# A change to a kernel

A Trainium2 kernel in raw Bass. Each change is traced through the code before it is run; then its result is given, and at the end why.

## The inputs

From the reference program:

~~~python
kernel_name = 'mk_decoder_postln_d4_seqx_r8_cb5e9e'
~~~

The reference program's inputs, by name, type and shape:

~~~text
x: float32 [32, 128, 128]
ctx_768: float32 [32, 77, 96]
mask_BxS_bf1: bool [32, 128]
mask_BxS2_bf1: bool [32, 77]
L0_attn_W_Q: float32 [32, 128, 32]
L0_attn_W_K: float32 [32, 128, 32]
L0_attn_W_V: float32 [256, 128, 1]
L0_attn_W_O: float32 [256, 1, 128]
L0_attn_b_Q: float32 [32, 32]
L0_attn_b_K: float32 [32, 32]
L0_attn_b_V: float32 [256, 1]
L0_attn_virtual_k: float32 [16, 32, 32]
L0_attn_virtual_v: float32 [16, 256, 1]
L0_xattn_Wq: float32 [128, 512]
L0_xattn_Wk: float32 [96, 512]
L0_xattn_Wv: float32 [96, 512]
L0_xattn_Wo: float32 [512, 128]
L0_xattn_bo: float32 [128]
L0_ffn_norm_scale: float32 [128]
L0_ffn_gate_w: float32 [128, 8]
L0_ffn_gate_b: float32 [8]
L0_ffn_mlp1_w: float32 [8, 128, 512]
L0_ffn_mlp1_b: float32 [8, 512]
L0_ffn_mlp2_w: float32 [8, 256, 128]
L0_ffn_mlp2_b: float32 [8, 128]
L1_attn_Wq: float32 [128, 128]
L1_attn_bq: float32 [128]
L1_attn_Wk: float32 [128, 128]
L1_attn_bk: float32 [128]
L1_attn_Wv: float32 [128, 128]
L1_attn_bv: float32 [128]
L1_attn_Wo: float32 [128, 128]
L1_attn_bo: float32 [128]
L1_xattn_w_q: float32 [128, 128]
L1_xattn_b_q: float32 [128]
L1_xattn_w_k: float32 [96, 128]
L1_xattn_b_k: float32 [128]
L1_xattn_w_v: float32 [96, 128]
L1_xattn_b_v: float32 [128]
L1_xattn_w_o: float32 [128, 128]
L1_xattn_b_o: float32 [128]
L1_ffn_router_w: float32 [128, 8]
L1_ffn_w1: float32 [8, 128, 128]
L1_ffn_w2: float32 [8, 128, 128]
L1_ffn_shared_gate_up: float32 [128, 256]
L1_ffn_shared_down: float32 [128, 128]
L1_ffn_shared_gate_w: float32 [128, 1]
L2_attn_Wq: float32 [128, 1024]
L2_attn_Wk: float32 [128, 1024]
L2_attn_Wv: float32 [128, 1024]
L2_attn_Wg: float32 [128, 1024]
L2_attn_bg: float32 [1024]
L2_attn_Wo: float32 [1024, 128]
L2_attn_ln1_w: float32 [128]
L2_attn_ln1_b: float32 [128]
L2_attn_ln2_w: float32 [128]
L2_attn_ln2_b: float32 [128]
L2_attn_W1: float32 [128, 512]
L2_attn_b1: float32 [512]
L2_attn_W2: float32 [512, 128]
L2_attn_b2: float32 [128]
L2_xattn_Wq: float32 [128, 128]
L2_xattn_Wk: float32 [96, 128]
L2_xattn_Wv: float32 [96, 128]
L2_xattn_W_film_in: float32 [128, 256]
L2_xattn_b_film_in: float32 [256]
L2_xattn_W_film_out: float32 [128, 256]
L2_xattn_b_film_out: float32 [256]
L2_xattn_g_norm_in: float32 [128]
L2_xattn_b_norm_in: float32 [128]
L2_xattn_g_norm_out: float32 [128]
L2_xattn_b_norm_out: float32 [128]
L2_xattn_g_ffn: float32 [128]
L2_xattn_b_ffn: float32 [128]
L2_xattn_W1: float32 [128, 512]
L2_xattn_b1: float32 [512]
L2_xattn_W2: float32 [512, 128]
L2_xattn_b2: float32 [128]
L2_xattn_log_dt: float32 [128]
L2_xattn_A_re: float32 [128, 64]
L2_xattn_A_im: float32 [128, 64]
L2_xattn_C_re: float32 [128, 64]
L2_xattn_C_im: float32 [128, 64]
L2_xattn_D_skip: float32 [128]
L2_xattn_mod_gate: float32 []
L2_ffn_Wg: float32 [128, 8]
L2_ffn_W1: float32 [8, 128, 512]
L2_ffn_b1: float32 [8, 512]
L2_ffn_W2: float32 [8, 512, 128]
L2_ffn_b2: float32 [8, 128]
L3_attn_Wq: float32 [128, 128]
L3_attn_bq: float32 [128]
L3_attn_Wk: float32 [128, 128]
L3_attn_bk: float32 [128]
L3_attn_Wv: float32 [128, 128]
L3_attn_bv: float32 [128]
L3_xattn_Wq: float32 [128, 128]
L3_xattn_bq: float32 [128]
L3_xattn_Wk: float32 [128, 96]
L3_xattn_bk: float32 [128]
L3_xattn_Wv: float32 [128, 96]
L3_xattn_bv: float32 [128]
L3_xattn_Wo: float32 [128, 128]
L3_xattn_bo: float32 [128]
L3_ffn_scale: float32 [128]
L3_ffn_centroids: float32 [8, 128]
L3_ffn_up_w: float32 [8, 128, 512]
L3_ffn_down_w: float32 [8, 256, 128]
~~~

## The kernel

This version passes the check below. Parts that the changes do not touch are left out, as marked.

~~~python
import math
from collections import namedtuple
from contextlib import ExitStack, contextmanager
import concourse.bass as bass
from concourse import mybir
ACT = mybir.ActivationFunctionType
ALU = mybir.AluOpType
AXX = mybir.AxisListType.X
F32 = mybir.dt.float32
U8 = mybir.dt.uint8
B_ALL = 32
P = 128
NB = 8
GB = 4
NG = NB // GB
GT = GB * P
L = 77
# ... lines 18 to 21 left out
def sublayer(nc, names):
    with ExitStack() as ctx:
        sems = {}
        nums = []
        for n in names.split():
            h = ctx.enter_context(nc.semaphore(f"{n}_{nc.next_id()}"))
            sems[n] = h
            nums.append(h.num)
        yield namedtuple("Semaphores", sems)(**sems), ctx
        nums.sort()
        first = prev = nums[0]
        for v in nums[1:] + [None]:
            if v is None or v != prev + 1:
                nc.gpsimd.sem_clear(range(first, prev + 1))
                first = v
            prev = v
        nc.all_engine_barrier()
def bc(ap, shape):
    return ap.broadcast_to(shape)
def pe_transpose4(nc, tiles, bank, ident):
    for j, t in enumerate(tiles):
        ins = nc.tensor.transpose(bank[:, j * P:(j + 1) * P], t, ident)
    return ins
def dve_ln_stats(nc, dve, E, s, k, src):
    st, mv = E.ln_stats[k % 2], E.ln_mv[k % 2]
    for b in range(GB):
        ins = nc.vector.bn_stats(st[:, b, :], src[:, b, :])
    ins.then_inc(s.ln_stats, 1)
    dve.wait_ge(s.ln_stats, k + 1)
    for b in range(GB):
        ins = nc.vector.bn_aggr(mv[:, b, :], st[:, b, :])
    ins.then_inc(s.ln_var, 1)
def dve_ln_apply(nc, dve, E, s, k, src, dst, scale=None, shift=None):
    mv, rstd = E.ln_mv[k % 2], E.ln_rstd[k % 2]
    dve.wait_ge(s.ln_std, k + 1)
    nc.vector.reciprocal(rstd[:], E.ln_std[k % 2][:]).then_inc(s.ln_rstd, 1)
    dve.wait_ge(s.ln_rstd, k + 1)
    for b in range(GB):
        ins = nc.vector.tensor_scalar(dst[:, b, :], src[:, b, :], mv[:, b, 0:1], rstd[:, b:b + 1],
                                      ALU.subtract, ALU.mult)
    if scale is not None:
        ins.then_inc(s.ln_core, 1)
        dve.wait_ge(s.ln_core, 2 * k + 1)
        ins = nc.vector.tensor_tensor(dst, dst, bc(scale.unsqueeze(1), [P, GB, P]), ALU.mult)
        ins.then_inc(s.ln_core, 1)
        dve.wait_ge(s.ln_core, 2 * k + 2)
        ins = nc.vector.tensor_tensor(dst, dst, bc(shift.unsqueeze(1), [P, GB, P]), ALU.add)
    return ins
def dve_layernorm(nc, dve, E, s, k, src, dst, scale=None, shift=None):
    dve_ln_stats(nc, dve, E, s, k, src)
    return dve_ln_apply(nc, dve, E, s, k, src, dst, scale, shift)
def act_table(nc, E, func):
    nc.scalar.activation(E.act_warm[:], E.eps5[:], func)
def act_layernorm(nc, act, E, s, k):
# ... lines 76 to 81 stand in the diff
def alloc_common(nc, ctx, E):
    def t(n, s, d=F32):
        return ctx.enter_context(nc.sbuf_tensor(n, s, d))
    E.x = t("x_res", [P, NB, P]); E.r = t("r_res", [P, NB, P]); E.xt = t("x_T", [P, NB * P]); E.ctxT = t("ctx_T", [DC, NB, L])
    E.vmask8 = t("vmask8", [P, NB, L], U8); E.tmask8 = t("tmask8", [P, NB], U8)
    E.act_warm = t("act_warm", [P, 1])
    E.ln_stats = [t(f"ln_stats{i}", [P, GB, 6]) for i in range(2)]
    E.ln_mv = [t(f"ln_mv{i}", [P, GB, 2]) for i in range(2)]
    E.ln_std = [t(f"ln_std{i}", [P, GB]) for i in range(2)]
    E.ln_rstd = [t(f"ln_rstd{i}", [P, GB]) for i in range(2)]
    E.ps = ctx.enter_context(nc.psum_tensor("banks", [P, 8, 512], F32))
    def scratch(c):
        return lambda n, s: c.enter_context(nc.sbuf_tensor(f"{n}_{nc.next_id()}", s, F32))
    E.scratch = scratch
def l0_attn(nc, E):
    W, PS = E.w, E.ps
    H, D, DV, VK = 32, 32, 8, 16
    K = P + VK
    NJ = H * D // P
    NR = H // 8
    N = NB * NR
    PB = 2
    NP = NB // PB
    PTOK = PB * P
# ... lines 106 to 108 left out
    S = P + DV
    SCALE = float(D) ** -0.5
    with sublayer(nc, "xt_ps xt u_ps rotB rot v vz kz kb_even kb_odd vp s_ps ms mx nx ex rz nm pt_ps pt zt_ps zt o_ps res" + LN) as (s, ctx):
        sb = E.scratch(ctx)
        QT = sb("QT", [P, 2, NJ, PTOK]); KT = sb("KT", [P, 2, NJ, PB, P]); KB = sb("KB", [P, 2, NJ // 2, 4, P])
        RA = sb("RA", [P, 2, PTOK]); RB = sb("RB", [P, 2, PTOK])
        VA = sb("VA", [P, 2, PB, H * DV]); VP = sb("VP", [P, 2, 16 * S])
        SM = sb("SM", [P, 3, 8, K]); SV = sb("SV", [P, 2, 8, VK]); MX = sb("MX", [P, 2, 8]); NX = sb("NX", [P, 2, 8])
        SU = sb("SU", [P, 2, 8]); RZ = sb("RZ", [P, 2, 8])
        PT = sb("PT", [P, 2, 9, P]); ZT = sb("ZT", [P, 2, P])
        R = E.r
# ... lines 120 to 129 left out
        with nc.Block() as block:
            @block.tensor
            def _(pe):
                for g in range(NG):
                    pe_transpose4(nc, [E.x[:, g * GB + b, :] for b in range(GB)], PS[:, 6 + g, :], E.ident).then_inc(s.xt_ps, 1)
                def produce(p, u):
                    k = NPROD * p + u
                    bank = PS[:, 2 + k % 2, :]
# ... lines 138 to 149 left out
                def scores(n):
                    p, t, r = n // NPR, n // NR, n % NR
                    b = t % PB
                    pe.wait_ge(s.rot, NU * p + NJ + (2 * r + 2 if b == 0 else NJ))
                    if n % 2 == 0:
                        pe.wait_ge(kb(n // 2), 64 * (n // 4 + 1))
                    if n >= 1:
                        pe.wait_ge(s.ms, n)
                    for jj in range(2):
                        j = 2 * r + jj
                        nc.tensor.matmul(PS[:, jj, :], QT[:, p % 2, j, b * P:(b + 1) * P],
                                         KB[:, n // 2 % 2, j % 4].rearrange("p i k -> p (i k)"), start=True, stop=True)
                    if n == 0:
                        pe.wait_ge(s.xt, NG)
                    if n % NR == NR - 1 and t:
                        pe.wait_ge(s.res, t)
                    for jj in range(2):
                        j = 2 * r + jj
                        ins = nc.tensor.matmul(PS[:, 7, jj * 64:(jj + 1) * 64], QT[:, p % 2, j, b * P:(b + 1) * P], W.vk[:, j, :], start=True, stop=True)
                    ins.then_inc(s.s_ps, 1)
                def mix(n, between):
                    r, p = n % NR, n % 2
                    z = PS[:, 6, 0:P]
                    half = lambda c: [nc.tensor.matmul(z, VP[:, n // 2 % 2, (8 * p + h) * P:(8 * p + h + 1) * P], PT[:, p, h, :],
                                                       start=p == 0 and h == 0, stop=False) for h in range(4 * c, 4 * c + 4)]
                    pe.wait_ge(s.nm, n + 1)
                    for c in range(3):
                        if c == 2:
                            for p_, u in between:
                                produce(p_, u)
                        k = 3 * n + c
                        if k >= 2:
                            pe.wait_ge(s.pt, k - 1)
                        if c < 2:
                            for i in range(4):
                                ins = nc.tensor.transpose(PS[:, 4 + k % 2, i * P:(i + 1) * P], SM[:, n % 3, 4 * c + i, 0:P], E.ident)
                        else:
                            if p == 0:
                                pe.wait_ge(s.vp, n // 2 + 1)
                                if n >= 2:
                                    pe.wait_ge(s.zt, n // 2)
                            half(0)
                            ins = nc.tensor.transpose(PS[:, 4 + k % 2, 0:P], SV[:, p].rearrange("p h k -> p (h k)"), E.ident)
                        ins.then_inc(s.pt_ps, 1)
                    pe.wait_ge(s.pt, 3 * n + 2)
                    half(1)
                    pe.wait_ge(s.pt, 3 * n + 3)
                    nc.tensor.matmul(z, W.vv[:, r, :], PT[:, p, 8, :], start=False, stop=p == 1).then_inc(s.zt_ps, 1)
                def project(t):
                    pe.wait_ge(s.zt, 2 * t + 2)
                    if t < NB - 1:
                        pe.wait_ge(s.ms, NR * (t + 1) + 3)
                    for c in range(2):
                        ins = nc.tensor.matmul(PS[:, 7, 256:256 + P], ZT[:, c, :], W.wo[:, c, :], start=c == 0, stop=c == 1)
                    ins.then_inc(s.o_ps, 1)
# ... lines 205 to 230 left out
            def _(act):
# ... lines 232 to 235 left out
                def values(m):
                    t = m // 2
                    act.wait_ge(s.v, t // PB + 1)
                    nc.scalar.copy(VP[:, m % 2].rearrange("k (h s) -> k h s", s=S)[:, :, 0:DV],
                                   VA[:, t // PB % 2, t % PB, (m % 2) * P:(m % 2 + 1) * P].rearrange("k (h d) -> k h d", d=DV)).then_inc(s.vp, 1)
# ... lines 241 to 248 left out
                for e in range(N + 3):
# ... lines 250 to 264 left out
                    if e < N:
# ... lines 266 to 268 left out
                        for h in range(8):
                            ins = nc.scalar.activation(SM[:, e % 3, h, :], SM[:, e % 3, h, :], ACT.Exp, scale=SCALE,
                                                       bias=NX[:, e % 2, h:h + 1], accum_out=SU[:, e % 2, h:h + 1])
# ... lines 272 to 305 left out
            def _(dve):
                def read(p, u):
                    k = NPROD * p + u
                    bank = PS[:, 2 + k % 2, :]
# ... lines 310 to 325 left out
                def reciprocal(n):
                    dve.wait_ge(s.ex, n + 1)
                    if n >= 2:
                        dve.wait_ge(s.nm, n - 1)
                    nc.vector.reciprocal(RZ[:, n % 2, :], SU[:, n % 2, :]).then_inc(s.rz, 1)
# ... lines 331 to 368 left out
def l0_xattn(nc, E, prefetch=()):
    W, PS = E.w, E.ps
    H, D = 8, 64
    NJ = H * D // P
    CG = GB * L
# ... lines 374 to 376 left out
    with sublayer(nc, "xt_ps xt u_ps ua ud vz pz rb s_ps mx sub ex sm rz nm pt_ps pt zt_ps zt o_ps res w_ld" + LN) as (s, ctx):
        sb = E.scratch(ctx)
        QT = sb("QT", [P, NJ, NB * P]); KT = sb("KT", [P, NJ, NB, 2, L]); VA = sb("VA", [P, NB, H * D])
        MX = sb("MX", [P, 2, H]); SM = sb("SM", [P, 3, H, L]); SU = sb("SU", [P, 2, H]); RZ = sb("RZ", [P, 2, H])
        PT = sb("PT", [P, 2, H, P]); ZT = sb("ZT", [P, 2, NJ * P])
        XB = E.r
# ... lines 383 to 397 left out
        with nc.Block() as block:
# ... lines 399 to 405 left out
            def _(pe):
# ... lines 407 to 422 left out
                def scores(t):
                    if t >= 2:
                        pe.wait_ge(s.sub, t - 1)
                    for j in range(NJ):
                        ins = nc.tensor.matmul(PS[:, 2 * (t % 2) + j // 2, j % 2 * 2 * L:(j % 2 + 1) * 2 * L], QT[:, j, t * P:(t + 1) * P],
                                               KT[:, j, t].rearrange("p o l -> p (o l)"), start=True, stop=True)
                    ins.then_inc(s.s_ps, 1)
# ... lines 430 to 438 left out
                def mix(t):
                    if t >= 1:
                        pe.wait_ge(s.zt, t)
                    for a in range(2):
                        pe.wait_ge(s.pt, 2 * t + a + 1)
                        for h in range(4 * a, 4 * a + 4):
                            ins = nc.tensor.matmul(PS[h % 2 * D:(h % 2 + 1) * D, 6, h // 2 * P:(h // 2 + 1) * P], VA[:, t, h * D:(h + 1) * D],
                                                   PT[:, t % 2, h, :], start=True, stop=True)
                    ins.then_inc(s.zt_ps, 1)
                def project(t):
                    pe.wait_ge(s.zt, t + 1)
                    if t >= 1:
                        pe.wait_ge(s.res, t)
                    for j in range(NJ):
                        ins = nc.tensor.matmul(PS[:, 7, 0:P], ZT[:, t % 2, j * P:(j + 1) * P], W.wo[:, j, :], start=j == 0, stop=j == NJ - 1)
                    ins.then_inc(s.o_ps, 1)
# ... lines 455 to 547 left out
def moe(nc, E, kind, coming=(), store=None):
    W, PS = E.w, E.ps
# ... lines 550 to 565 left out
    with sublayer(nc, "rm_stats rm_var rm_m2 rm_ms rm_std rm_rstd tn xt_ps xt cn cn_ps cn_row lg_ps lg m8 m8m rep sel sub ex "
                      "selx den rden wt wt_ps wtT_ps wtT b2_ps acc0 accb b1 "
                      "xo c_ld st h_ps act_done dve_h glu sig gs gl2 lin hid y_ps acc res" + LN) as (s, ctx):
        sb = E.scratch(ctx)
        TN = sb("TN", [P, NB, P]) if rms else None
# ... lines 571 to 577 left out
        R = sb("R", [P, NB, P])
        CN = sb("CN", [P, NE]); CNR = sb("CNR", [P, NE]); HALF = sb("HALF", [P, P]) if kind == "gated" else None
        b1p = sb("b1p", [P, NE, 2]) if kind == "swiglu" else None
        src = TN if rms else E.x
        with nc.Block() as block:
# ... lines 583 to 681 left out
            def _(act):
# ... lines 683 to 689 left out
                for u, (e, g) in enumerate(units):
# ... lines 691 to 698 left out
                    if kind == "gelu":
                        for j in range(4):
                            act.wait_ge(s.h_ps, first[u] + j + 1)
                            ins = nc.scalar.activation(HT[:, u % 2, j, :], PS[:, (first[u] + j) % 4, :], ACT.Gelu,
                                                       bias=W.b1[:, e, j:j + 1]).then_inc(s.act_done, 1)
# ... lines 704 to 740 left out
            def _(dve):
                if rms:
                    for g in range(NG):
                        st, mv = E.ln_stats[g], E.ln_mv[g]
# ... lines 745 to 901 left out
def l1_attn(nc, E):
    W, PS = E.w, E.ps
    H, D = 16, 8
    with sublayer(nc, "xt_ps xt qk_ps v_ps neg pos ex q v kv_ps kvm ks kvd n_ps den rz zn zt_ps zt o_ps rb res" + LN) as (s, ctx):
        sb = E.scratch(ctx)
        NEGP = sb("NEG", [P, 2 * NG, GT]); Q = sb("Q", [P, 2 * NG, GT])
        V = sb("V", [P, NB, P + 1])
        KVD = sb("KVD", [P, 2, P + H]); KS = sb("KS", [P, NB]); DEN = sb("DEN", [P, 2, H]); RZ = sb("RZ", [P, 2, H])
        ZN = sb("ZN", [P, 2, P]); ZT = sb("ZT", [P, 2, P]); R = E.r
        with nc.Block() as block:
            @block.tensor
            def _(pe):
# ... lines 914 to 940 left out
                def project(t):
                    pe.wait_ge(s.zn, t + 1)
                    if t >= 2:
                        pe.wait_ge(s.res, t - 1)
                    else:
                        pe.wait_ge(s.q, 2 * NG)
                    nc.tensor.transpose(PS[:, 4 + t % 2, 0:P], ZN[:, t % 2, :], E.ident).then_inc(s.zt_ps, 1)
                    pe.wait_ge(s.zt, t + 1)
                    o = PS[:, 4 + t % 2, P:2 * P]
                    nc.tensor.matmul(o, ZT[:, t % 2, :], W.wo, start=True, stop=True).then_inc(s.o_ps, 1)
# ... lines 951 to 958 left out
            def _(act):
                for g in range(NG):
                    act.wait_ge(s.xt_ps, g + 1)
                    nc.scalar.copy(E.xt[:, g * GT:(g + 1) * GT], PS[:, g, :]).then_inc(s.xt, 1)
                for c in range(2 * NG):
                    act.wait_ge(s.neg, c + 1)
                    nc.scalar.activation(NEGP[:, c, :], NEGP[:, c, :], ACT.Exp).then_inc(s.ex, 1)
                act_table(nc, E, ACT.Sqrt)
                for t in range(NB):
                    act.wait_ge(s.zt_ps, t + 1)
                    nc.scalar.copy(ZT[:, t % 2, :], PS[:, 4 + t % 2, 0:P]).then_inc(s.zt, 1)
# ... lines 970 to 973 left out
            def _(pool):
                nc.gpsimd.memset(V[:, :, P:P + 1], 1.0)
                nc.gpsimd.tensor_tensor(R[:], E.x[:], bc(W.bo.unsqueeze(1), [P, NB, P]), ALU.add).then_inc(s.rb, 1)
                for c in range(2 * NG):
                    pool.wait_ge(s.ex, c + 1)
                    pool.wait_ge(s.pos, c + 1)
                    nc.gpsimd.tensor_tensor(Q[:, c, :], Q[:, c, :], NEGP[:, c, :], ALU.add).then_inc(s.q, 1)
            @block.vector
            def _(dve):
                for c in range(2 * NG):
# ... lines 984 to 986 left out
                    nc.vector.tensor_scalar(Q[:, c, :], PS[:, 2 + c, :], b, 0.0, ALU.add, ALU.max).then_inc(s.pos, 1)
                for g in range(NG):
                    dve.wait_ge(s.v_ps, g + 1)
                    nc.vector.tensor_tensor(V[:, g * GB:(g + 1) * GB, 0:P], PS[:, 6 + g, :].rearrange("p (b d) -> p b d", b=GB),
                                            bc(W.bv.unsqueeze(1), [P, GB, P]), ALU.add).then_inc(s.v, 1)
                def mask_summary(t):
# ... lines 993 to 998 left out
                    nc.vector.tensor_scalar(KVD[:, t % 2, P:P + H], E.headmask, KS[:, t:t + 1], None, ALU.mult).then_inc(s.kvd, 1)
                def normalise(t):
# ... lines 1001 to 1004 left out
                    nc.vector.reciprocal(RZ[:, t % 2, :], DEN[:, t % 2, :]).then_inc(s.rz, 1)
                    dve.wait_ge(s.rz, t + 1)
                    if t >= 2:
                        dve.wait_ge(s.zt_ps, t - 1)
                    nc.vector.tensor_tensor(ZN[:, t % 2, :].rearrange("p (h d) -> p h d", d=D), n[:, 0:P].rearrange("p (h d) -> p h d", d=D),
                                            bc(RZ[:, t % 2, :].unsqueeze(2), [P, H, D]), ALU.mult).then_inc(s.zn, 1)
                for t in range(NB + 2):
# ... lines 1012 to 1015 left out
                    if t >= 2:
                        u = t - 2
                        dve.wait_ge(s.o_ps, u + 1)
                        if u == 0:
                            dve.wait_ge(s.rb, 1)
                        nc.vector.tensor_tensor(R[:, u, :], PS[:, 4 + u % 2, P:2 * P], R[:, u, :], ALU.add).then_inc(s.res, 1)
                    if t == GB + 1:
                        dve.wait_ge(s.res, GB)
                        dve_ln_stats(nc, dve, E, s, 0, grp(R, 0))
                    if t == NB:
                        dve_ln_apply(nc, dve, E, s, 0, grp(R, 0), grp(E.x, 0))
                dve.wait_ge(s.res, NB)
                dve_layernorm(nc, dve, E, s, 1, grp(R, 1), grp(E.x, 1))
def xattn16(nc, E):
# ... lines 1030 to 1175 stand in the diff
                        if i >= 3:
                            dve.wait_ge(s.pt_ps, 4 * (i - 2))
# ... lines 1178 to 1204 stand in the diff
def l2_attn(nc, E):
    gla(nc, E)
    ffn(nc, E)
def gla(nc, E):
    W, PS = E.w, E.ps
    H, D, C = 16, 64, 64
    HD = H * D
    NJ = HD // P
    ORDER = []
    for c in range(-2, NB):
        for n, t in (("G", c + 2), ("QD", c), ("Q", c + 2), ("QT", c + 1), ("S1", c), ("K", c + 2), ("e", c + 2), ("KT", c + 1),
                     ("ES", c + 1), ("O", c), ("l", c + 2), ("DF", c + 1), ("r", c + 2), ("V", c + 2), ("OT", c), ("SC", c + 1), ("OUT", c)):
            if 0 <= t < NB:
                ORDER.append((n, t))
    UNITS = [u for u in ORDER if u[0].isupper()]
    POS = {u: k for k, u in enumerate(UNITS)}
    with sublayer(nc, "xt_ps xt xn zero pair gb u eg lg la lm sq qc kc ssq ssm lss rn qn kn v0 v1 exs kqd rt dece dec qt kt qdt at s1 oe ot res" + LN) as (s, ctx):
        sb = E.scratch(ctx)
        XN = sb("XN", [P, NB, P])
# ... lines 1224 to 1240 left out
        with nc.Block() as block:
            @block.tensor
            def _(pe):
                for g in range(NG):
                    pe.wait_ge(s.xn, g + 1)
                    pe_transpose4(nc, [XN[:, g * GB + b, :] for b in range(GB)], PS[:, g, :], E.ident).then_inc(s.xt_ps, 1)
                pe.wait_ge(s.xt, NG)
                for k, (n, t) in enumerate(UNITS):
# ... lines 1249 to 1257 left out
                    elif n in ("QT", "KT"):
                        pe.wait_ge(s.qn if n == "QT" else s.kn, t + 1)
                        src = (QN if n == "QT" else KN)[:, t % 2, :]
# ... lines 1261 to 1421 left out
                        nc.vector.tensor_copy((QN if n == "Q" else KN)[:, p], pr).then_inc(s.qc if n == "Q" else s.kc, 1)
# ... lines 1423 to 1461 left out
def ffn(nc, E, post_norm=False):
    W, PS = E.w, E.ps
    NH = 4
    with sublayer(nc, "xn xt_ps xt h_ps hid y_ps xr res po pr" + LN) as (s, ctx):
        sb = E.scratch(ctx)
        XN = sb("XN", [P, NB, P]); HT = sb("HT", [P, NG, NH, GT]); R = sb("R", [P, NB, P])
# ... lines 1468 to 1527 left out
def l2_xattn_in(nc, E, prefetch=(), stores=None, coming=()):
    W, PS = E.w, E.ps
    H, D, TOP = 4, 32, 32
    CG = GB * L
    NRD = TOP // 8
    with sublayer(nc, "xt_ps xt q_ps q k_ps k v_ps v xn tm mb s_ps sc m8 wk sub ex ne nx exn den rden wh aw att at_ps at c_ps ct f_ps f x1 x2 mk bf w_ld st_x c_ld st" + LN) as (s, ctx):
        sb = E.scratch(ctx)
        U = sb("U", [P, NB, P]); FO = sb("FO", [P, NB, 2 * P])
        vmask = sb("vmask", [P, NB, L]); tmask = sb("tmask", [P, NB])
        QT = sb("QT", [P, NG, GT]); KT = sb("KT", [P, NB, L]); V = sb("V", [L, NB, P]); XN = sb("XN", [P, NB, P])
        MB = sb("MB", [P, NB, L]); TM = sb("TM", [P, NB])
        SC = sb("SC", [P, NG, H, GB, L]); WK = sb("WK", [P, H, GB, L]); M8 = sb("M8", [P, NG, NRD, H, GB, 8])
# ... lines 1540 to 1542 left out
        with nc.Block() as block:
# ... lines 1544 to 1630 left out
            def _(dve):
# ... lines 1632 to 1664 left out
                for g in range(NG):
# ... lines 1666 to 1668 left out
                    for r in range(NRD):
                        src = SC[:, g] if r == 0 else WK[:]
# ... lines 1671 to 1697 left out
def s4d_kernel(nc, E, k_dram, prefetch=()):
    W = E.w
# ... lines 1700 to 1703 left out
        sb = E.scratch(ctx)
# ... lines 1705 to 1822 left out
def s4d_conv(nc, E, k_dram, u_dram, y_dram, prefetch):
    PS = E.ps
    DCH = 16
    NCH = P // DCH
    with sublayer(nc, "u_ld t_ld0 t_ld1 ur_ps ur y_ps y y_st w_ld") as (s, ctx):
        sb = E.scratch(ctx)
        U = sb("U", [P, B_ALL, P]); Y = sb("Y", [P, B_ALL, P]); T = sb("T", [P, 2, DCH, P]); UR = sb("UR", [P, B_ALL, P])
        t_ld = [s.t_ld0, s.t_ld1]
        with nc.Block() as block:
            @block.sync
            def _(sp):
                sp.dma_start(U[:], u_dram).then_inc(s.u_ld, 16)
                for c in range(NCH):
                    if c >= 2:
                        sp.wait_ge(s.y_ps, c - 1)
                    src = k_dram[c * DCH:(c + 1) * DCH, :]
# ... lines 1839 to 1880 left out
    ffn(nc, E, post_norm=True)
def l3_attn(nc, E):
    W = E.w
    PS = E.ps
    with sublayer(nc, "xt_ps xt qk_ps qk v_ps v s_ps mx sub ex pt_ps pt z_ps rz zn res" + LN) as (s, ctx):
        sb = E.scratch(ctx)
        QT = sb("QT", [P, 2, GT]); KT = sb("KT", [P, 2, GT]); VA = sb("VA", [P, 2, GB, P + 1])
        nmax = sb("nmax", [P, 2, GB]); SM = sb("SM", [P, 2, GB, P]); PT = sb("PT", [P, 2, GB, P])
        rz = sb("rz", [P, 2, GB]); R = sb("R", [P, NB, P])
        with nc.Block() as block:
# ... lines 1891 to 1920 left out
            def _(act):
# ... lines 1922 to 1931 left out
                for g in range(NG):
                    act.wait_ge(s.pt_ps, g + 1)
                    nc.scalar.copy(PT[:, g].rearrange("p b q -> p (b q)"), PS[:, 2 + g, :]).then_inc(s.pt, 1)
# ... lines 1935 to 1938 left out
            def _(dve):
                for g in range(NG):
                    nc.vector.memset(VA[:, g, :, P:P + 1], 1.0)
                    dve.wait_ge(s.v_ps, g + 1)
                    nc.vector.tensor_tensor(VA[:, g, :, 0:P], PS[:, 6 + g, :].rearrange("p (b d) -> p b d", b=GB),
                                            bc(W.bv.unsqueeze(1), [P, GB, P]), ALU.add).then_inc(s.v, 1)
                for g in range(NG):
                    sc = PS[:, g, :].rearrange("p (b k) -> p b k", b=GB)
                    dve.wait_ge(s.s_ps, g + 1)
                    nc.vector.tensor_reduce(nmax[:, g, :], sc, AXX, ALU.max).then_inc(s.mx, 1)
                    dve.wait_ge(s.mx, g + 1)
                    nc.vector.tensor_tensor(SM[:, g], sc, bc(nmax[:, g, :].unsqueeze(2), [P, GB, P]), ALU.subtract).then_inc(s.sub, 1)
                for g in range(NG):
                    dve.wait_ge(s.z_ps, g + 1)
# ... lines 1953 to 1955 left out
                    ins.then_inc(s.rz, 1)
                    dve.wait_ge(s.rz, g + 1)
# ... lines 1958 to 1961 left out
                    ins.then_inc(s.res, 1)
                    dve.wait_ge(s.res, g + 1)
# ... lines 1964 to 1978 left out
        E.weights[layer] = namedtuple("Weights", w)(**w)
    return todo
def load_block(nc, todo):
    with sublayer(nc, "ld_sp ld_act") as (s, ctx):
        with nc.Block() as block:
            @block.sync
            def _(sp):
                part = todo[0::2]
                for dst, src in part:
                    sp.dma_start(dst, src).then_inc(s.ld_sp, 16)
# ... lines 1989 to 1991 left out
            def _(act):
                part = todo[1::2]
                for dst, src in part:
                    act.dma_start(dst, src).then_inc(s.ld_act, 16)
                if part:
                    act.wait_ge(s.ld_act, 16 * len(part))
def decoder(nc, dram, out):
    with ExitStack() as top:
        E = Environment()
        E.weights = {}
        alloc_common(nc, top, E)
        scratch_dram = lambda n, shape: nc.dram_tensor(n, shape, F32, kind="Internal").ap()
        k_dram = scratch_dram("s4d_k_dram", [P, 2 * P])
        u_dram = scratch_dram("s4d_u_dram", [P, B_ALL, P])
        y_dram = scratch_dram("s4d_y_dram", [P, B_ALL, P])
        x_dram = scratch_dram("x_mid_dram", [P, B_ALL, P])
        fo_dram = scratch_dram("film_dram", [P, B_ALL, 2 * P])
        def consts(ctx, which):
            todo, c = [], {}
            for key, ap in dram.items():
                if key.startswith(which):
                    t = ctx.enter_context(nc.sbuf_tensor("sb_" + key, list(ap.shape), F32))
                    c[key[len(which):]] = t[:]
                    todo.append((t[:], ap))
# ... lines 2016 to 2022 stand in the diff
        with ExitStack() as first:
            c, todo = consts(first, "a_")
            E.blockmask, E.cos, E.sin, E.causal = c["blockmask"], c["cos"], c["sin"], c["causal"]
            E.gla_sum, E.gla_after, E.gla_upto, E.gla_tril = c["gla_sum"], c["gla_after"], c["gla_upto"], c["gla_tril"]
            todo += load_weights(nc, first, E, dram, LAYER_A)
            SHARED = 7812
            shared = first.enter_context(nc.sbuf_tensor("shared_weights", [P, SHARED], F32))
            turns = {}
            for layer in ("l0_attn", "l2_attn"):
                w, at, pairs = {}, 0, []
                for key, ap in dram.items():
                    if key.startswith(layer + "__"):
                        shape = list(ap.shape)
# ... lines 2036 to 2081 left out
def layout(i):
# ... lines 2083 to 2138 left out
    put("l3_xattn", wq=g("Wq").T, wk=g("Wk").T, wv=g("Wv").T, wo=g("Wo").T, bq=col(g("bq")), bk=col(g("bk")), bv=rep(g("bv")), bo=rep(g("bo")))
    g = lambda n: i["L3_ffn_" + n]
    put("l3_ffn", scale=rep(g("scale")), gw=g("centroids").T, w1=g("up_w").transpose(1, 0, 2), w2=esplit(g("down_w")))
    d["x"] = i["x"].transpose(1, 0, 2)
    d["ctxT"] = i["ctx_768"].transpose(2, 0, 1)
    d["vmask"] = np.broadcast_to(i["mask_BxS2_bf1"].view(np.uint8)[None], (P, B_ALL, L))
    d["tmask"] = i["mask_BxS_bf1"].view(np.uint8).T
    return {k: np.ascontiguousarray(a) for k, a in d.items()} | shape_constants()
def shape_constants():
    import numpy as np
    f = np.float32
    p, q = np.arange(P)[:, None], np.arange(P)[None]
    full = lambda v: np.full((P, 1), v, f)
    c = {"c_ident": np.eye(P, dtype=f), "c_ones_row": np.ones((1, P), f), "c_eps5": full(1e-5), "c_eps6": full(1e-6),
# ... lines 2153 to 2158 stand in the diff
    sign = np.where(np.arange(32) < 16, -1, 1)[:, None]
    c["a_cos"] = np.tile(np.cos(angle), (4, 1)).astype(f)
    c["a_sin"] = np.tile(np.sin(angle) * sign, (4, 1)).astype(f)
    c["a_causal"] = np.where(np.arange(P + 16)[None] <= p + 16, 0, -1e30).astype(f)
    same = p // 64 == q // 64
    c["a_gla_sum"] = (same & np.where(q < 64, p > q, p <= q)).astype(f)
    c["a_gla_after"] = (same & (p > q)).astype(f)
    upto = p % 64 <= np.arange(64)[None]
    c["a_gla_upto"] = (upto / 64.0).astype(f)
    c["a_gla_tril"] = upto.astype(f)
    return c
def kernel(**inputs):
    import numpy as _np
    import concourse.bacc as _bacc
# ... lines 2173 to 2183 left out
~~~

## The check

Each version is built for the chip and then run in the instruction-level simulator with its race detector on. The run must end, and the outputs must be finite and agree with the reference within bounds. A version can fail by a data race, a semaphore race, a deadlock, NaN or inf, wrong values, a read of memory that it has not written, or a refusal by the build. The simulator fills memory that was never written with NaN and refuses most reads of bytes that still belong to an earlier tile.

## Change 1, to the kernel above

~~~diff
--- before.py
+++ after.py
@@ -76,6 +76,18 @@
     act.wait_ge(s.ln_var, k + 1)
     nc.scalar.activation(E.ln_std[k % 2][:], E.ln_mv[k % 2][:, :, 1], ACT.Sqrt,
                          bias=E.eps5[:]).then_inc(s.ln_std, 1)
+def act_rstd(nc, act, E, s, k):
+    act.wait_ge(s.ln_var, k + 1)
+    nc.scalar.activation(E.ln_std[k % 2][:], E.ln_mv[k % 2][:, :, 1], ACT.Ln, bias=E.eps5[:]).then_inc(s.ln_std, 1)
+    act.wait_ge(s.ln_std, k + 1)
+    nc.scalar.activation(E.ln_rstd[k % 2][:], E.ln_std[k % 2][:], ACT.Exp, scale=-0.5).then_inc(s.ln_rstd, 1)
+def dve_ln_scale(nc, dve, E, s, k, src, dst):
+    mv, rstd = E.ln_mv[k % 2], E.ln_rstd[k % 2]
+    dve.wait_ge(s.ln_rstd, k + 1)
+    for b in range(GB):
+        ins = nc.vector.tensor_scalar(dst[:, b, :], src[:, b, :], mv[:, b, 0:1], rstd[:, b:b + 1], ALU.subtract, ALU.mult)
+    return ins
+EXP_LN = "natural_log_exp_and_others"
 LN = " ln_stats ln_var ln_std ln_rstd ln_core"
 def grp(x, g):
     return x[:, g * GB:(g + 1) * GB, :]
@@ -1030,146 +1042,192 @@
     W, PS = E.w, E.ps
     H, D = 16, 8
     CG = GB * L
-    S = P + D
-    with sublayer(nc, "xt_ps xt q_ps q k_ps k v_ps v vz vb pz kd rb s_ps mx sub ex sm rz nm pt_ps pt zt_ps zt o_ps res" + LN) as (s, ctx):
+    S = D + 1
+    HS = H * S
+    TAIL = 4 * L
+    with sublayer(nc, "xt_ps xt k_ps k kd v_ps v one q_ps q s_ps mx sub ex pt_ps pt z_ps rz zn zt_ps zt o_ps rb res" + LN) as (s, ctx):
         sb = E.scratch(ctx)
-        QT = sb("QT", [P, NG, GT]); KT = sb("KT", [P, NB, L]); VA = sb("VA", [L, NB, P]); VB = sb("VB", [P, 2, H * S])
-        KD = sb("KD", [P, 2, H, L]); MX = sb("MX", [P, 2, H]); SM = sb("SM", [P, 3, H, L])
-        PT = sb("PT", [P, 2, H, P]); SU = sb("SU", [P, 2, H]); RZ = sb("RZ", [P, 2, H]); ZT = sb("ZT", [P, 2, P])
+        XT = sb("XT", [P, 2, GT]); QT = sb("QT", [P, 2, GT]); KT = sb("KT", [P, 2, GB, L]); KD = sb("KD", [P, 2, GB, 4, L])
+        VA = sb("VA", [L, 2, GB, H, S])
+        MX = sb("MX", [P, 2, H]); SM = sb("SM", [P, 3, H, L]); PT = sb("PT", [L, 2, H, P])
+        RZ = sb("RZ", [P, 2, H]); ZN = sb("ZN", [P, 2, H, D]); ZT = sb("ZT", [P, 2, P])
         XB = E.r
+        order = [("X", 0), ("K", 0), ("V", 0), ("Q", 0)]
+        for i in range(NB + 2):
+            if i >= 2:
+                order += [("T", 4 * (i - 2) + a) for a in range(4)]
+            if i // GB + 1 < NG:
+                order.append(("XKVQ"[i % GB], i // GB + 1))
+        place = {item: k for k, item in enumerate(order)}
+        def bank_of(kind, n):
+            return PS[:, 4 + place[kind, n] % 2, :]
+        def bank_free(pe, kind, n):
+            k = place[kind, n] - 2
+            if k >= 0:
+                before, m = order[k]
+                pe.wait_ge({"T": s.pt, "X": s.xt, "K": s.k, "V": s.v, "Q": s.q}[before], m + 1)
+        def z_of(t):
+            return PS[:, 6 + t % 2, 0:HS].rearrange("p (h e) -> p h e", e=S)
+        def zt_of(t):
+            return PS[:, 6 + t % 2, 256:256 + P]
+        def o_of(t):
+            return PS[:, 6 + t % 2, 384:384 + P]
         with nc.Block() as block:
             @block.tensor
             def _(pe):
-                for g in range(NG):
-                    nc.tensor.matmul(PS[:, 2 + g, 0:CG], W.wk, E.ctxT[:, g * GB:(g + 1) * GB, :].rearrange("c b l -> c (b l)"),
-                                     start=True, stop=True).then_inc(s.k_ps, 1)
-                    for b in range(GB):
-                        ins = nc.tensor.matmul(PS[0:L, 4 + g, b * P:(b + 1) * P], E.ctxT[:, g * GB + b, :], W.wv, start=True, stop=True)
-                    ins.then_inc(s.v_ps, 1)
-                for g in range(NG):
-                    pe_transpose4(nc, [E.x[:, g * GB + b, :] for b in range(GB)], PS[:, g, :], E.ident).then_inc(s.xt_ps, 1)
-                for g in range(NG):
-                    pe.wait_ge(s.xt, g + 1)
-                    nc.tensor.matmul(PS[:, 6 + g, :], W.wq, E.xt[:, g * GT:(g + 1) * GT], start=True, stop=True).then_inc(s.q_ps, 1)
+                def unit(g, u):
+                    kind = "XKVQ"[u]
+                    bank = bank_of(kind, g)
+                    bank_free(pe, kind, g)
+                    if kind == "X":
+                        pe_transpose4(nc, [E.x[:, g * GB + b, :] for b in range(GB)], bank, E.ident).then_inc(s.xt_ps, 1)
+                    elif kind == "K":
+                        nc.tensor.matmul(bank[:, 0:CG], W.wk, E.ctxT[:, g * GB:(g + 1) * GB, :].rearrange("c b l -> c (b l)"),
+                                         start=True, stop=True).then_inc(s.k_ps, 1)
+                    elif kind == "V":
+                        for b in range(GB):
+                            ins = nc.tensor.matmul(bank[0:L, b * P:(b + 1) * P], E.ctxT[:, g * GB + b, :], W.wv, start=True, stop=True)
+                        ins.then_inc(s.v_ps, 1)
+                    else:
+                        pe.wait_ge(s.xt, g + 1)
+                        nc.tensor.matmul(bank, W.wq, XT[:, g % 2, :], start=True, stop=True).then_inc(s.q_ps, 1)
                 def scores(t):
-                    pe.wait_ge(s.kd, t + 1)
-                    if t % GB == 0:
-                        pe.wait_ge(s.q, t // GB + 1)
+                    g, b = t // GB, t % GB
+                    if b == 0:
+                        pe.wait_ge(s.q, g + 1)
+                        pe.wait_ge(s.kd, g + 1)
                     if t >= 1:
                         pe.wait_ge(s.sub, t)
-                    else:
-                        pe.wait_ge(s.k, NG)
-                        pe.wait_ge(s.xt, NG)
-                    for a in range(4):
-                        ins = nc.tensor.matmul(PS[:, a, 0:4 * L], QT[:, t // GB, (t % GB) * P:(t % GB + 1) * P],
-                                               KD[:, t % 2, 4 * a:4 * a + 4, :].rearrange("p h l -> p (h l)"), start=True, stop=True)
+                    for c in range(4):
+                        ins = nc.tensor.matmul(PS[:, c, 0:TAIL], QT[32 * c:32 * (c + 1), g % 2, b * P:(b + 1) * P],
+                                               KD[32 * c:32 * (c + 1), g % 2, b].rearrange("p i l -> p (i l)"), start=True, stop=True)
                     ins.then_inc(s.s_ps, 1)
-                def transpose4(t, a):
+                def weights_T(t, a):
                     k = 4 * t + a
-                    if k >= 2:
-                        pe.wait_ge(s.pt, k - 1)
-                    else:
-                        pe.wait_ge(s.v, k + 1)
+                    if a == 0:
+                        pe.wait_ge(s.ex, t + 1)
+                    bank_free(pe, "T", k)
                     for h in range(4):
-                        ins = nc.tensor.transpose(PS[0:L, 4 + k % 2, h * P:(h + 1) * P], SM[:, t % 3, 4 * a + h, :], E.ident)
+                        ins = nc.tensor.transpose(bank_of("T", k)[0:L, h * P:(h + 1) * P], SM[:, t % 3, 4 * a + h, :], E.ident)
                     ins.then_inc(s.pt_ps, 1)
-                def mix(t, i):
-                    pe.wait_ge(s.nm, t + 1)
-                    pe.wait_ge(s.vb, t + 1)
-                    transpose4(t, 0)
-                    transpose4(t, 1)
+                def mix(t, a):
+                    g, b = t // GB, t % GB
+                    pe.wait_ge(s.pt, 4 * t + a + 1)
+                    if a == 0:
+                        pe.wait_ge(s.v, g + 1)
+                        if t >= 2:
+                            pe.wait_ge(s.res, t - 1)
+                    for h in range(4 * a, 4 * a + 4):
+                        ins = nc.tensor.matmul(z_of(t)[:, h, :], PT[:, t % 2, h, :], VA[:, g % 2, b, h, :], start=True, stop=True)
+                    if a == 3:
+                        ins.then_inc(s.z_ps, 1)
+                def out_T(t):
+                    pe.wait_ge(s.zn, t + 1)
+                    nc.tensor.transpose(zt_of(t), ZN[:, t % 2].rearrange("p h d -> p (h d)"), E.ident).then_inc(s.zt_ps, 1)
+                def project(t):
+                    pe.wait_ge(s.zt, t + 1)
+                    nc.tensor.matmul(o_of(t), ZT[:, t % 2, :], W.wo, start=True, stop=True).then_inc(s.o_ps, 1)
+                for u in range(4):
+                    unit(0, u)
+                for i in range(NB + 3):
                     if i < NB:
                         scores(i)
+                    t = i - 2
+                    if 0 <= t < NB:
+                        weights_T(t, 0)
+                        weights_T(t, 1)
+                    if i >= 3:
+                        out_T(i - 3)
+                    if 0 <= t < NB:
+                        mix(t, 0)
+                        weights_T(t, 2)
+                        mix(t, 1)
+                        weights_T(t, 3)
+                    if i // GB + 1 < NG:
+                        unit(i // GB + 1, i % GB)
                     if i >= 3:
                         project(i - 3)
-                    if t < 2:
-                        pe.wait_ge(s.q, NG)
-                    else:
-                        pe.wait_ge(s.res, t - 1)
-                    for a in range(4):
-                        pe.wait_ge(s.pt, 4 * t + a + 1)
-                        for h in range(4 * a, 4 * a + 4):
-                            ins = nc.tensor.matmul(PS[:, 6 + t % 2, 0:P], VB[:, t % 2, h * P:(h + 1) * P], PT[:, t % 2, h, :],
-                                                   start=h == 0, stop=h == H - 1)
-                        if a < 2:
-                            transpose4(t, a + 2)
-                    ins.then_inc(s.zt_ps, 1)
-                def project(t):
-                    pe.wait_ge(s.zt, t + 1)
-                    nc.tensor.matmul(PS[:, 6 + t % 2, P:2 * P], ZT[:, t % 2, :], W.wo, start=True, stop=True).then_inc(s.o_ps, 1)
-                for i in range(NB + 3):
-                    if i < 2:
-                        scores(i)
-                    elif i < NB + 2:
-                        mix(i - 2, i)
-                    else:
-                        project(i - 3)
+                    if 0 <= t < NB:
+                        mix(t, 2)
+                        mix(t, 3)
             @block.scalar
             def _(act):
-                act_table(nc, E, ACT.Exp)
-                for g in range(NG):
-                    act.wait_ge(s.xt_ps, g + 1)
-                    nc.scalar.copy(E.xt[:, g * GT:(g + 1) * GT], PS[:, g, :]).then_inc(s.xt, 1)
-                for g in range(NG):
-                    act.wait_ge(s.q_ps, g + 1)
-                    nc.scalar.activation(QT[:, g, :], PS[:, 6 + g, :], ACT.Identity, bias=W.bq).then_inc(s.q, 1)
-                act.wait_ge(s.pz, 1)
-                for i in range(NB + 2):
-                    if i >= 2:
-                        t = i - 2
+                nc.scalar.preload_act_table_set(EXP_LN)
+                def unit(g, u):
+                    bank = bank_of("XKVQ"[u], g)
+                    if u == 0:
+                        act.wait_ge(s.xt_ps, g + 1)
+                        if g >= 2:
+                            act.wait_ge(s.q_ps, g - 1)
+                        nc.scalar.copy(XT[:, g % 2, :], bank).then_inc(s.xt, 1)
+                    elif u == 1:
+                        act.wait_ge(s.k_ps, g + 1)
+                        if g >= 2:
+                            act.wait_ge(s.kd, g - 1)
+                        nc.scalar.activation(KT[:, g % 2].rearrange("p b l -> p (b l)"), bank[:, 0:CG], ACT.Identity, bias=W.bk).then_inc(s.k, 1)
+                    elif u == 3:
+                        act.wait_ge(s.q_ps, g + 1)
+                        if g >= 2:
+                            act.wait_ge(s.s_ps, GB * (g - 1))
+                        nc.scalar.activation(QT[:, g % 2, :], bank, ACT.Identity, bias=W.bq).then_inc(s.q, 1)
+                for u in range(4):
+                    unit(0, u)
+                for i in range(NB + 4):
+                    t = i - 2
+                    if 0 <= t < NB:
                         for a in range(4):
                             k = 4 * t + a
                             act.wait_ge(s.pt_ps, k + 1)
                             if a == 0 and t >= 2:
-                                act.wait_ge(s.zt_ps, t - 1)
-                            nc.scalar.copy(PT[0:L, t % 2, 4 * a:4 * a + 4, :].rearrange("p h q -> p (h q)"), PS[0:L, 4 + k % 2, :]).then_inc(s.pt, 1)
+                                act.wait_ge(s.z_ps, t - 1)
+                            nc.scalar.copy(PT[:, t % 2, 4 * a:4 * a + 4, :].rearrange("p h q -> p (h q)"), bank_of("T", k)[0:L, :]).then_inc(s.pt, 1)
+                            if a == 1 and i >= 3:
+                                act.wait_ge(s.zt_ps, i - 2)
+                                if i >= 5:
+                                    act.wait_ge(s.o_ps, i - 4)
+                                nc.scalar.copy(ZT[:, (i - 3) % 2, :], zt_of(i - 3)).then_inc(s.zt, 1)
+                    elif t == NB:
+                        act.wait_ge(s.zt_ps, NB)
+                        act.wait_ge(s.o_ps, NB - 2)
+                        nc.scalar.copy(ZT[:, (NB - 1) % 2, :], zt_of(NB - 1)).then_inc(s.zt, 1)
+                    if i // GB + 1 < NG:
+                        unit(i // GB + 1, i % GB)
                     if i < NB:
                         act.wait_ge(s.sub, i + 1)
                         nc.scalar.activation(SM[:, i % 3], SM[:, i % 3], ACT.Exp, scale=float(D) ** -0.5).then_inc(s.ex, 1)
-                    if i == NB - 1:
-                        act_layernorm(nc, act, E, s, 0)
-                    if i >= 2:
-                        act.wait_ge(s.zt_ps, t + 1)
-                        if t >= 2:
-                            act.wait_ge(s.o_ps, t - 1)
-                        nc.scalar.copy(ZT[:, t % 2, :], PS[:, 6 + t % 2, 0:P]).then_inc(s.zt, 1)
-                act_layernorm(nc, act, E, s, 1)
+                    if i >= 7 and (i - 7) % GB == 0:
+                        act_rstd(nc, act, E, s, (i - 7) // GB)
             @block.gpsimd
             def _(pool):
-                def keys(t):
-                    pool.wait_ge(s.k, t // GB + 1)
-                    if t >= 2:
-                        pool.wait_ge(s.s_ps, t - 1)
-                    nc.gpsimd.tensor_tensor(KD[:, t % 2], bc(KT[:, t, :].unsqueeze(1), [P, H, L]),
-                                            bc(E.headmask[:].unsqueeze(2), [P, H, L]), ALU.mult).then_inc(s.kd, 1)
-                keys(0)
-                keys(1)
-                nc.gpsimd.memset(VB[:], 0.0).then_inc(s.vz, 1)
+                nc.gpsimd.memset(VA[:, :, :, :, D:S], 1.0).then_inc(s.one, 1)
                 nc.gpsimd.tensor_tensor(XB[:], E.x[:], bc(W.bo.unsqueeze(1), [P, NB, P]), ALU.add).then_inc(s.rb, 1)
-                pool.wait_ge(s.vz, 1)
-                for t in range(NB):
-                    pool.wait_ge(s.v, t // GB + 1)
-                    if t >= 2:
-                        pool.wait_ge(s.zt_ps, t - 1)
-                    nc.gpsimd.tensor_copy(VB[0:L, t % 2, :].rearrange("k (h s) -> k h s", s=S)[:, :, 0:D],
-                                          VA[:, t, :].rearrange("k (h d) -> k h d", d=D)).then_inc(s.vb, 1)
-                    pool.wait_ge(s.rz, t + 1)
-                    nc.gpsimd.tensor_tensor(SM[:, t % 3], SM[:, t % 3], bc(RZ[:, t % 2, :].unsqueeze(2), [P, H, L]), ALU.mult).then_inc(s.nm, 1)
-                    if t + 2 < NB:
-                        keys(t + 2)
+                for g in range(NG):
+                    pool.wait_ge(s.k, g + 1)
+                    if g >= 2:
+                        pool.wait_ge(s.s_ps, GB * (g - 1))
+                    nc.gpsimd.tensor_tensor(KD[:, g % 2], bc(KT[:, g % 2].unsqueeze(2), [P, GB, 4, L]),
+                                            bc(E.mask4.unsqueeze(1).unsqueeze(3), [P, GB, 4, L]), ALU.mult).then_inc(s.kd, 1)
             @block.vector
             def _(dve):
-                for g in range(NG):
-                    dve.wait_ge(s.k_ps, g + 1)
-                    nc.vector.tensor_scalar(KT[:, g * GB:(g + 1) * GB, :].rearrange("p b l -> p (b l)"), PS[:, 2 + g, 0:CG], W.bk, None,
-                                            ALU.add).then_inc(s.k, 1)
+                def values(g):
                     dve.wait_ge(s.v_ps, g + 1)
-                    nc.vector.tensor_tensor(VA[:, g * GB:(g + 1) * GB, :], PS[0:L, 4 + g, :].rearrange("p (b n) -> p b n", n=P),
-                                            bc(W.bv[0:L].unsqueeze(1), [L, GB, P]), ALU.add).then_inc(s.v, 1)
-                nc.vector.memset(PT[64:P], 0.0).then_inc(s.pz, 1)
-                for i in range(NB + 3):
+                    if g == 0:
+                        dve.wait_ge(s.one, 1)
+                    if g >= 2:
+                        dve.wait_ge(s.z_ps, GB * (g - 1))
+                    nc.vector.tensor_tensor(VA[:, g % 2, :, :, 0:D].rearrange("k b h d -> k b h d"),
+                                            bank_of("V", g)[0:L].rearrange("k (b h d) -> k b h d", b=GB, d=D),
+                                            bc(W.bv[0:L].rearrange("k (h d) -> k h d", d=D).unsqueeze(1), [L, GB, H, D]), ALU.add).then_inc(s.v, 1)
+                values(0)
+                for i in range(NB + 5):
+                    if 4 <= i < NB + 4:
+                        t = i - 4
+                        dve.wait_ge(s.o_ps, t + 1)
+                        if t == 0:
+                            dve.wait_ge(s.rb, 1)
+                        nc.vector.tensor_tensor(XB[:, t, :], o_of(t), XB[:, t, :], ALU.add).then_inc(s.res, 1)
                     if i < NB:
-                        sc = PS[:, 0:4, 0:4 * L].rearrange("p a (h l) -> p a h l", l=L)
+                        sc = PS[:, 0:4, 0:TAIL].rearrange("p a (h l) -> p a h l", l=L)
                         dve.wait_ge(s.s_ps, i + 1)
                         nc.vector.tensor_reduce(MX[:, i % 2, :].rearrange("p (a h) -> p a h", a=4), sc, AXX, ALU.max).then_inc(s.mx, 1)
                         dve.wait_ge(s.mx, i + 1)
@@ -1178,27 +1236,24 @@
                         nc.vector.tensor_tensor(SM[:, i % 3].rearrange("p (a h) l -> p a h l", a=4), sc,
                                                 bc(MX[:, i % 2, :].rearrange("p (a h) -> p a h", a=4).unsqueeze(3), [P, 4, 4, L]),
                                                 ALU.subtract).then_inc(s.sub, 1)
-                    if i >= 3:
-                        t = i - 3
-                        dve.wait_ge(s.o_ps, t + 1)
-                        if t == 0:
-                            dve.wait_ge(s.rb, 1)
-                        nc.vector.tensor_tensor(XB[:, t, :], PS[:, 6 + t % 2, P:2 * P], XB[:, t, :], ALU.add).then_inc(s.res, 1)
-                        if t == GB - 1:
-                            dve.wait_ge(s.res, GB)
-                            dve_ln_stats(nc, dve, E, s, 0, grp(XB, 0))
-                    if i == NB:
-                        dve_ln_apply(nc, dve, E, s, 0, grp(XB, 0), grp(E.x, 0))
-                    if i < NB:
-                        t = i
-                        dve.wait_ge(s.ex, t + 1)
-                        nc.vector.tensor_reduce(SU[:, t % 2, :], SM[:, t % 3], AXX, ALU.add).then_inc(s.sm, 1)
-                        dve.wait_ge(s.sm, t + 1)
+                    if i >= 7 and (i - 7) % GB == 0:
+                        g = (i - 7) // GB
+                        dve.wait_ge(s.res, GB * (g + 1))
+                        dve_ln_stats(nc, dve, E, s, g, grp(XB, g))
+                    if i < NB and i // GB + 1 < NG and i % GB == 2:
+                        values(i // GB + 1)
+                    if 2 <= i < NB + 2:
+                        t = i - 2
+                        z = z_of(t)
+                        dve.wait_ge(s.z_ps, t + 1)
+                        nc.vector.reciprocal(RZ[:, t % 2, :], z[:, :, D]).then_inc(s.rz, 1)
+                        dve.wait_ge(s.rz, t + 1)
                         if t >= 2:
-                            dve.wait_ge(s.nm, t - 1)
-                        nc.vector.reciprocal(RZ[:, t % 2, :], SU[:, t % 2, :]).then_inc(s.rz, 1)
-                dve.wait_ge(s.res, NB)
-                dve_layernorm(nc, dve, E, s, 1, grp(XB, 1), grp(E.x, 1))
+                            dve.wait_ge(s.zt_ps, t - 1)
+                        nc.vector.tensor_tensor(ZN[:, t % 2], z[:, :, 0:D], bc(RZ[:, t % 2, :].unsqueeze(2), [P, H, D]), ALU.mult).then_inc(s.zn, 1)
+                    if i >= 8 and (i - 8) % GB == 0:
+                        g = (i - 8) // GB
+                        dve_ln_scale(nc, dve, E, s, g, grp(XB, g), grp(E.x, g))
 def l1_xattn(nc, E): xattn16(nc, E)
 def l3_xattn(nc, E): xattn16(nc, E)
 LN_MIN = math.log(1e-6)
@@ -2016,7 +2071,7 @@
             return c, todo
         c, common = consts(top, "c_")
         E.ident, E.ones_row, E.eps5, E.eps6, E.one = c["ident"], c["ones_row"], c["eps5"], c["eps6"], c["one"]
-        E.ln2_20, E.headmask, E.flip = c["ln2_20"], c["headmask"], c["flip"]
+        E.ln2_20, E.headmask, E.flip, E.mask4 = c["ln2_20"], c["headmask"], c["flip"], c["mask4"]
         def run(layer, fn, **kw):
             E.w = E.weights[layer]
             fn(nc, E, **kw)
@@ -2153,6 +2208,7 @@
          "c_one": full(1), "c_ln2_20": full(20 * np.log(2)),
          "c_headmask": (p // 8 == np.arange(16)[None]).astype(f), "a_blockmask": (p // 8 == q // 8).astype(f),
          "k_times": np.broadcast_to(np.arange(P, dtype=f), (P, P)).copy()}
+    c["c_mask4"] = ((p // 8) % 4 == np.arange(4)[None]).astype(f)
     c["c_flip"] = np.eye(P, dtype=f)[::-1].copy()
     freq = f(10000.0) ** (np.arange(16, dtype=f) / f(16))
     angle = np.arange(P, dtype=f)[None] / np.concatenate([freq, freq])[:, None]
~~~

### Trace

1. The diff in order.
- New helpers: `act_rstd` (Ln then Exp on ACT, `s.ln_std`, `s.ln_rstd`), `dve_ln_scale`, and the table name `EXP_LN`.
- `xattn16` names and buffers: S=9, HS=144, TAIL=308, new XT, QT, KT, KD, VA, PT, ZN, ZT, and `order`/`place` over banks 4 and 5.
- PE body: `unit`, `scores` on 32-row slices into banks 0 to 3, `weights_T`, `mix`, `out_T`, `project` in banks 6 and 7.
- ACT body, Pool body (memset of ones, XB, KD), DVE body (`values`, residual, softmax, normalise, LN).
- `E.mask4` and `c_mask4`.

2. Bank ring 4/5. With NB=8, NG=2, `order` gives X0,K0,V0,Q0 = 0..3, X1=4, K1=5, T0..T3=6..9, V1=10, T4..T7=11..14, Q1=15, T8=16 onward. Does PE issue in that order? At i=2 it issues T0,T1,T2,T3, then `unit(1, 2)`, and at i=3 T4..T7, then Q1. The two match. `bank_free` waits for the consumer of place-2: X1 waits `s.v`>=1, K1 `s.q`>=1, T0 `s.xt`>=2, T1 `s.k`>=2, V1 `s.pt`>=3, T5 (place 12) `s.v`>=2, Q1 `s.pt`>=7, T9 (place 17) `s.q`>=2. Every reuse of either bank is covered.

3. Scores. Does the head layout hold? `QT[32 * c:32 * (c + 1)...]` holds heads 4c..4c+3, and mask4 is `(p // 8) % 4 == i`, so column block i of bank c is head 4c+i, which the `(a h)` view of SM expects. The start partitions 0, 32, 64 and 96 are the row tiles the Trainium skill's TensorE page lists. Its PSUM page warns about different row tiles in one bank; here row tile c always writes bank c, and `s.sub`>=t precedes rewriting. 308 columns fit a bank.

4. KD operands. `KT[:, g % 2].unsqueeze(2)` is [P,4,1,77] and mask4 becomes [P,1,4,1]; both broadcast to [P,4,4,77], three free dimensions, SBUF only, so Pool may read them. Pool waits `s.k`>=g+1, and PE waits `s.kd`>=g+1.

5. VA. Who writes column 8? The Pool memset of `D:S`, with `s.one`; DVE waits for it before `values(0)`, and PE waits `s.v`>=g+1, so the ones for both slots are ordered through DVE. The memset pattern has strides 576, 144, 9 over counts 2, 4, 16, one uniform run of stride 9. The values add has one PSUM input and three free dimensions at most. `mix` takes PT [77,128] and VA [77,9]; both now contract over exactly 77 rows, so the removed zero fill of `PT[64:P]` is no longer needed, and the padded VB is gone together with its fill. Output is [128,9] at h*9, each matmul complete in itself, so clearing bits in the bank loses no data.

6. Banks 6/7. For t=0, bank 6: z at 0:144, zt at 256:384, o at 384:512. DVE reads z after `s.z_ps`>=1, and `out_T(0)` waits `s.zn`>=1. ACT copies after `s.zt_ps`>=1, project waits `s.zt`>=1, DVE adds after `s.o_ps`>=1, and `mix(2, 0)` waits `s.res`>=1. While ACT reads bank 6 at i=3, PE's mix is in bank 7. At t=7 the same chain runs in bank 7. No pair of engines meets in a bank.

7. Middle trip for deadlock, i=7. PE: scores(7) waits sub 7, T(5) waits ex 6, `out_T(4)` waits zn 5 (DVE i=6), mix(5,0) waits res 4 (DVE i=7 top, o_ps 4 from PE i=6). ACT: two PT copies, then `act.wait_ge(s.zt_ps, 5)`; PE issues out_T(4) after those two transposes, needing nothing later from ACT. Then sub 8, then ln_var 1. DVE: res 4, sub 8 (pt_ps 20 from PE i=6), `dve_ln_stats(0)`, then z_ps 6. DVE publishes ln_var before it waits on z_ps. No cycle.

8. First trips, i=0..3. At i=2 DVE does sub 3, then `values(1)` waits v_ps 2; PE reaches V1 after T3 and mix(0,1), which need only ACT's pt and v>=1. DVE then waits z_ps 1, and PE's mix(0,2), mix(0,3) follow V1. ACT at i=2 does four copies and then sub 3, already done. At i=3 ACT waits q_ps 2, which PE issues before project(0). This closes.

9. Last trips. PE ends at i=10 with out_T(7), project(7). ACT at i=10 has t==NB: zt_ps 8, o_ps 6, ZT[1], whose old reader project(5) is o_ps 6. DVE i=11 takes o_ps 8, res 8, stats for g=1; ACT i=11 runs `act_rstd(1)`; DVE i=12 scales g=1. DVE scales g=0 at i=8. Ranges 11, 12 and 13 all fit.

10. Buffer reuse. Could DVE overwrite SM too soon? At i=3 it waits pt_ps>=4, which is all of t=0. PT[0] at t=2 waits z_ps>=1. ZN waits zt_ps t-1. RZ at t follows z_ps t+1, which PE reaches after waiting zn t. XT, QT, KT, KD and VA have two slots for two groups, so are never reused.

11. LN. exp(-0.5·ln(var+eps)) is 1/std. ACT waits `s.ln_std` between Ln and Exp, and DVE waits `s.ln_rstd`; ACT had waited ln_var, so DVE's own read of mv is ordered as well. `s.ln_rstd` has only ACT as incrementer here. E.x is overwritten at i=8 after Pool's read (`s.rb`) and PE's transposes (ordered through s_ps).

12. Tables. Identity, Copy, Exp and Ln are used. The skill's ScalarE page puts exp and ln in `natural_log_exp_and_others` and says cheap functions sit in every set. Whether `preload_act_table_set` takes this string is not settled by the printed lines.

13. Values. Ones column gives the sum of exp; ZN = z/sum; `bv` is inside VA; wo gets ZT in (h d) rows as before; bo comes with XB.

14. Space. Scratch falls from about 17600 to 14650 words per partition, since VB is gone. mask4 adds 16 bytes (plus any padding) to the lifetime of the whole kernel; other stages' totals cannot be formed.

15. Weighing: no race, cycle or stale read was found. The riskiest new access is PE's rewrite of bank 6/7 columns by mix(t,0), closed by `pe.wait_ge(s.res, t - 1)`. Residual risk is a build refusal over the table preload, the memset pattern or 16 bytes of space. The forecast is a pass.

Verdict before the run: it passes the check (chance of passing: 85 in 100).

### Result

The version passed the check. It also gave the right result on a Trainium2 chip.

## Why change 1 passed

A near version failed with a data race:

~~~text
PsumBankConflict: PSUM bank conflict (core 0): DVE READ(banks) and the earlier PE WRITE(banks) both use PSUM bank 0, partitions 0-31, and nothing orders them: the earlier instruction is PE instruction #1454 and engine DVE is only synchronized with PE instructions through #1445.
Prior Instruction I-6172 :  PE Matmult wait:S[zn_6049]>=1 out=[dt.float32@banks_set+308:[[4096, 128], [1, 128]]] in=[dt.float32@sb_c_ident_set:[[128, 128], [1, 128]], dt.float32@ZN_6069_set:[[256, 128], [1, 128]]] start_tensor_calc=True stop_tensor_calc=True is_transpose=True tile_size=(128, 128) tile_position=(0, 0)  update:S[zt_ps_6050]++1
[cut]
~~~

From that version to this one (the hunks that bear on the fault; 9 others are left out):

~~~diff
--- before.py
+++ after.py
@@ -1053,30 +1053,37 @@
         RZ = sb("RZ", [P, 2, H]); ZN = sb("ZN", [P, 2, H, D]); ZT = sb("ZT", [P, 2, P])
         XB = E.r
-        UNITS = "XKVQ"
-        def unit_bank(g, u):
-            return PS[:, 4 + u, :] if g == 0 else PS[:, 7, :]
+        order = [("X", 0), ("K", 0), ("V", 0), ("Q", 0)]
+        for i in range(NB + 2):
+            if i >= 2:
+                order += [("T", 4 * (i - 2) + a) for a in range(4)]
+            if i // GB + 1 < NG:
+                order.append(("XKVQ"[i % GB], i // GB + 1))
+        place = {item: k for k, item in enumerate(order)}
+        def bank_of(kind, n):
+            return PS[:, 4 + place[kind, n] % 2, :]
+        def bank_free(pe, kind, n):
+            k = place[kind, n] - 2
+            if k >= 0:
+                before, m = order[k]
+                pe.wait_ge({"T": s.pt, "X": s.xt, "K": s.k, "V": s.v, "Q": s.q}[before], m + 1)
         def z_of(t):
-            return PS[:, 6, (t % 2) * HS:(t % 2 + 1) * HS].rearrange("p (h e) -> p h e", e=S)
+            return PS[:, 6 + t % 2, 0:HS].rearrange("p (h e) -> p h e", e=S)
         def zt_of(t):
-            return PS[:, t % 2, TAIL:TAIL + P]
+            return PS[:, 6 + t % 2, 256:256 + P]
         def o_of(t):
-            return PS[:, 2 + t % 2, TAIL:TAIL + P]
+            return PS[:, 6 + t % 2, 384:384 + P]
         with nc.Block() as block:
             @block.tensor
             def _(pe):
                 def unit(g, u):
-                    bank = unit_bank(g, u)
-                    if u == 0:
-                        if g >= 1:
-                            pe.wait_ge(s.q, g)
+                    kind = "XKVQ"[u]
+                    bank = bank_of(kind, g)
+                    bank_free(pe, kind, g)
+                    if kind == "X":
                         pe_transpose4(nc, [E.x[:, g * GB + b, :] for b in range(GB)], bank, E.ident).then_inc(s.xt_ps, 1)
-                    elif u == 1:
-                        if g >= 1:
-                            pe.wait_ge(s.xt, g + 1)
+                    elif kind == "K":
                         nc.tensor.matmul(bank[:, 0:CG], W.wk, E.ctxT[:, g * GB:(g + 1) * GB, :].rearrange("c b l -> c (b l)"),
                                          start=True, stop=True).then_inc(s.k_ps, 1)
-                    elif u == 2:
-                        if g >= 1:
-                            pe.wait_ge(s.k, g + 1)
+                    elif kind == "V":
                         for b in range(GB):
                             ins = nc.tensor.matmul(bank[0:L, b * P:(b + 1) * P], E.ctxT[:, g * GB + b, :], W.wv, start=True, stop=True)
@@ -1115,5 +1117,5 @@
                         pe.wait_ge(s.v, g + 1)
                         if t >= 2:
-                            pe.wait_ge(s.zn, t - 1)
+                            pe.wait_ge(s.res, t - 1)
                     for h in range(4 * a, 4 * a + 4):
                         ins = nc.tensor.matmul(z_of(t)[:, h, :], PT[:, t % 2, h, :], VA[:, g % 2, b, h, :], start=True, stop=True)
@@ -1122,11 +1124,7 @@
                 def out_T(t):
                     pe.wait_ge(s.zn, t + 1)
-                    if t >= 2:
-                        pe.wait_ge(s.zt, t - 1)
                     nc.tensor.transpose(zt_of(t), ZN[:, t % 2].rearrange("p h d -> p (h d)"), E.ident).then_inc(s.zt_ps, 1)
                 def project(t):
                     pe.wait_ge(s.zt, t + 1)
-                    if t >= 2:
-                        pe.wait_ge(s.res, t - 1)
                     nc.tensor.matmul(o_of(t), ZT[:, t % 2, :], W.wo, start=True, stop=True).then_inc(s.o_ps, 1)
                 for u in range(4):
~~~

The easiest place to break is a PSUM bank shared by PE and another engine. Here banks 0 to 3 hold only scores, and `pe.wait_ge(s.sub, t)` keeps PE from rewriting them until DVE has read them.

The transposed output lives in `PS[:, 6 + t % 2, 256:256 + P]`, beside the z and o of the same t. One chain takes turns in that bank: z_ps, DVE, zn, `out_T`, zt_ps, ACT copy, zt, `project`, o_ps, DVE add, res. Then `pe.wait_ge(s.res, t - 1)` in `mix` admits t+2.

The near version put the transpose at `PS[:, t % 2, TAIL:TAIL + P]`. Its message shows a PE transpose at offset 308 of bank 0, waiting zn>=1, so it is `out_T(0)`. In the order printed for this version, PE issues that after `scores(3)` and the eight transposes of `weights_T(1, 0)` and `weights_T(1, 1)`, which fits the nine instructions from #1445 to #1454; the s_ps of `scores(3)` has by then released DVE to read banks 0 to 3. The DVE read is likely the reduce or subtract of those scores; the message does not print it. The columns are disjoint, but the rule goes by bank and partitions: the message says so, and the Trainium skill's PSUM page says two engines must be kept apart per bank × quadrant, not per address. `pe.wait_ge(s.zn, t + 1)` proves only that an older z was read, not that the current scores were.

The trace in hindsight. Step 6 decided it: it walks z, zt and o through banks 6 and 7 with their semaphores, and step 3 closes banks 0 to 3 with `s.sub`. The place numbers of step 2, the counts at i=7, the last trips and the word totals near 17600 and 14650 all recount correctly. The pass settles the doubts left in steps 12, 14 and 15: the build took the table preload, the memset pattern and the extra mask. Step 12 rested on a call whose definition is not printed.

To carry over. When a PSUM layout is repacked, check for each PE write which other engine may be reading or writing any column of that bank in the same quadrant with nothing ordering the two; where one may, a wait that frees only the written columns is not enough.
